# A change to a kernel

A Trainium2 kernel in raw Bass. Each change is traced through the code before it is run; then its result is given, and at the end why.

## The inputs

From the reference program:

~~~python
kernel_name = 'mk_seq_preln_d2_jaxref_r4_984b71'
~~~

The reference program's inputs, by name, type and shape:

~~~text
L0_attn_x: float32 [8, 1024, 256]
L0_attn_gamma1: float32 [256]
L0_attn_beta1: float32 [256]
L0_attn_wq: float32 [256, 16, 16]
L0_attn_wk: float32 [256, 16, 16]
L0_attn_wv: float32 [256, 16, 16]
L0_attn_wo: float32 [16, 16, 256]
L0_attn_w1: float32 [256, 1024]
L0_attn_b1: float32 [1024]
L0_attn_w2: float32 [1024, 256]
L0_attn_b2: float32 [256]
L0_ffn_Win: float32 [256, 64]
L0_ffn_bin_: float32 [64]
L0_ffn_W1: float32 [64, 16]
L0_ffn_b1: float32 [64, 16]
L0_ffn_W2: float32 [64, 16]
L0_ffn_b2: float32 [64]
L0_ffn_Wout: float32 [64, 256]
L0_ffn_bout: float32 [256]
L1_attn_Wq: float32 [256, 256]
L1_attn_bq: float32 [256]
L1_attn_Wl: float32 [256, 64]
L1_attn_bl: float32 [64]
L1_attn_Wk: float32 [64, 256]
L1_attn_bk: float32 [256]
L1_attn_Wv: float32 [64, 256]
L1_attn_bv: float32 [256]
L1_attn_Wo: float32 [256, 256]
L1_attn_bo: float32 [256]
L1_ffn_Wg: float32 [8, 256, 256]
L1_ffn_Wu: float32 [8, 256, 256]
L1_ffn_Wd: float32 [8, 256, 256]
L1_ffn_Wr: float32 [256, 8]
L1_ffn_temperature: float32 [1]
~~~

## The kernel

This version passes the check below. Parts that the changes do not touch are left out, as marked.

~~~python
# ... lines 1 to 4 stand in the diff
ALU = mybir.AluOpType
ACT = mybir.ActivationFunctionType
F32 = mybir.dt.float32
F16 = mybir.dt.float16
AX_X = mybir.AxisListType.X
P = 128
BATCH, TOKENS, D = 8, 1024, 256
TT = TOKENS // P
NB = 512
IB = TOKENS // NB
KC = D // P
HEADS, DH = 16, 16
# ... lines 17 to 20 left out
LATENT = 64
EXPERTS, EI = 8, 256
ET = EI // P
# ... lines 24 to 35 stand in the diff
SCALE = DH ** -0.5
ZONE_CENTER = 1.0 / math.e
ZONE_LOWER = 0.5 - math.log(4.0 / 3.0)
ZONE_UPPER = 0.5
class Signal:
    def __init__(self, sem, per_batch, at_start=0):
        self.sem, self.per_batch, self.at_start = sem, per_batch, at_start
    def at(self, b, n):
        return b * self.per_batch + self.at_start + n
def build(nc, a, out):
    nc.disable_value_cache = True
    ctx = ExitStack()
    with ctx:
        def sb(name, shape, dt=F32):
            return ctx.enter_context(nc.sbuf_tensor(name, shape, dt))
        def signal(name, per_batch=1, at_start=0):
            return Signal(ctx.enter_context(nc.semaphore(name)), per_batch, at_start)
        def split_weight(name, shape):
            return sb(name + "_hi", shape, F16), sb(name + "_lo", shape, F16)
# ... lines 55 to 59 left out
        wq1 = split_weight("wq1", [P, KC, D])
        wk1 = split_weight("wk1", [LATENT, D])
# ... lines 62 to 78 left out
        bq = sb("bq", [P, KC])
        bk = sb("bk", [P, KC])
        bl = sb("bl", [LATENT, 1])
# ... lines 82 to 87 left out
        ident16 = sb("ident16", [P, P], F16)
        head_mask = sb("head_mask", [P, 2, P])
        ones_tok = sb("ones_tok", [P, P])
        before = sb("before", [P, EXPERTS, EXPERTS])
        eps = sb("eps", [P, 2, TT // 2])
        neg_half = sb("neg_half", [P, TT // 2])
        x_tok = sb("x_tok", [P, TT, D])
        r0 = sb("r0", [P, 2 * TT * D])
# ... lines 96 to 112 stand in the diff
            return region[:, start:start + size].rearrange(pattern, **kw)
        y_tok = view(r0, 0, TT * D, "p (t d) -> p t d", d=D)
        n_tok = view(r0, TT * D, TT * D, "p (t d) -> p t d", d=D)
        probs = view(r0, 0, P_SLOTS * NB, "p (s n) -> p s n", n=NB)
        kv_tok = view(r1, 0, TT * 2 * D, "p (t n) -> p t n", n=2 * D)
        v_aug = view(r1, 0, TT * HEADS * 32, "p (t h c) -> p t h c", h=HEADS, c=32)
        h_ff = view(r2, 0, FT * NB, "p (f n) -> p f n", n=NB)
        attT0 = view(r2, 0, KC * TOKENS, "p (c n) -> p c n", c=KC)
        den0 = view(r2, 2048, 2 * NB, "p (s n) -> p s n", n=NB)
        gtmp = view(r2, 3072, 2 * NB, "p (s n) -> p s n", n=NB)
# ... lines 123 to 143 stand in the diff
        hi_split = signal("hi_split")
        lo_split = signal("lo_split")
        setup_step = signal("setup_step")
# ... lines 147 to 185 left out
        k1_full = signal("k1_full", 4)
        k1_hi_done = signal("k1_hi_done", 4)
        k1_lo_done = signal("k1_lo_done", 4)
        q1_full = signal("q1_full", 4)
        q1_hi_done = signal("q1_hi_done", 4)
        q1_lo_done = signal("q1_lo_done", 4)
# ... lines 192 to 211 stand in the diff
        route_step = signal("route_step", ROUTE_STEPS)
        route_exp = signal("route_exp", 3)
        gate_full = signal("gate_full", EXPERTS * 4)
# ... lines 215 to 218 left out
        moe_done = signal("moe_done", EXPERTS * TT, at_start=1)
        stored = signal("stored", 64, at_start=1)
        def stage(region, start, rows, shape):
            n = math.prod(shape)
            names = "abc"[:len(shape)]
            v = region[0:rows, start:start + n]
# ... lines 225 to 229 left out
        st_kv = stage(r3, 2048, P, [KC, 2 * D])
# ... lines 231 to 260 left out
        plain_loads = [
# ... lines 262 to 267 left out
            (b1[:], column(dr["L0_attn_b1"], P)), (bq[:], column(dr["L1_attn_bq"], P)),
            (bk[:], column(dr["L1_attn_bk"], P)), (bl[:], column(dr["L1_attn_bl"], LATENT)),
# ... lines 270 to 272 left out
        for s in range(2):
            rows = slice(s * M0, (s + 1) * M0)
            plain_loads += [
                (bin2[rows, :], column(dr["L0_ffn_bin_"], M0)),
                (w1p[rows, :], halves(w1p, dr["L0_ffn_W1"])[s]), (b1p[rows, :], halves(b1p, dr["L0_ffn_b1"])[s]),
                (w2p[rows, :], halves(w2p, dr["L0_ffn_W2"])[s]),
            ]
        zeroed_loads = [(wo1[32 * c:32 * c + DH, :, :],
                         dr["L1_attn_Wo"].rearrange("(g c r) n -> c r g n", g=GROUPS, c=GH)[c])
                        for c in range(GH)]
        zeroed_loads.append((wo1[DH:DH + 1, 0, :], dr["L1_attn_bo"].rearrange("(a n) -> a n", a=1)))
        zeroed_loads.append((b2p[0:M0, :], column(dr["L0_ffn_b2"], M0)))
        N_LOADS = sum(len(x[0]) for x in split_plan) + len(plain_loads) + len(zeroed_loads)
# ... lines 286 to 291 stand in the diff
            for loads, _, _ in split_plan:
                for dst, src in loads:
                    sp.dma_start(dst, src).then_inc(weights_loaded.sem, 16)
            with nc.allow_non_contiguous_dma(reason="a few KB of per-partition vectors, once"):
                for dst, src in plain_loads:
                    sp.dma_start(dst, src).then_inc(weights_loaded.sem, 16)
            sp.wait_ge(setup_step.sem, 2)
            with nc.allow_non_contiguous_dma(reason="one of them is a per-partition vector"):
# ... lines 300 to 325 stand in the diff
            pool.memset(b2p[:], 0.0).then_inc(setup_step.sem, 1)
# ... lines 327 to 339 stand in the diff
                               pattern=[[-1, EXPERTS], [1, EXPERTS]], channel_multiplier=0)\
                .then_inc(setup_step.sem, 1)
            mask = head_mask[:].rearrange("p a (h d) -> p a h d", d=DH)
# ... lines 343 to 354 stand in the diff
                for s in range(2):
                    half = slice(s * TT // 2, (s + 1) * TT // 2)
                    pool.wait_ge(stats_done.sem, stats_done.at(b, norm * TT + (s + 1) * TT // 2))
                    pool.tensor_tensor(var_eps[:, half], mv[:, half, 1], eps[:, which_eps, :], ALU.add)\
                        .then_inc(eps_added.sem, 1)
                    pool.wait_ge(eps_added.sem, eps_added.at(b, norm * 2 + s + 1))
                    pool.tensor_tensor(rstd[:, half], var_eps[:, half], neg_half[:], ALU.pow)\
                        .then_inc(rstd_done.sem, 1)
            with pool.Fori(0, BATCH) as b:
                pool.wait_ge(moe_done.sem, moe_done.at(b, 0))
                for s in range(2):
                    half = slice(s * TT // 2, (s + 1) * TT // 2)
                    pool.dma_start(x_tok[:, half, :], x_view[b, :, half, :]).then_inc(x_loaded.sem, 16)
# ... lines 368 to 372 left out
                pool.memset(v_aug[:, :, :, DH:32], 1.0).then_inc(v_ones_done.sem, 1)
                rstds(b, 3, 0)
                pool.wait_ge(norm_done.sem, norm_done.at(b, 4 * TT))
                pool.tensor_tensor(x_tok[:], x_tok[:], bout_all[:].unsqueeze(1).to_broadcast([P, TT, D]),
# ... lines 377 to 380 left out
        def _(act):
            act.wait_ge(weights_loaded.sem, 16 * N_LOADS)
            for _, staged, (hi, _) in split_plan:
                act.activation(hi[:], staged, ACT.Copy).then_inc(hi_split.sem, 1)
            def xT_his(b, n, affine):
                for k in range(4):
# ... lines 387 to 392 left out
                    else:
                        act.activation(dst, bank[XT_BANK[n] + k][:], ACT.Copy).then_inc(xT_hi_done.sem, 1)
            with act.Fori(0, BATCH) as b:
                xT_his(b, 0, True)
                xT_his(b, 1, True)
                for i in range(IB):
                    for f in range(FT):
# ... lines 400 to 403 left out
                        act.activation(h_ff[:, f, :], bank[4 + f % 4][:], ACT.Gelu, bias=b1[:, f:f + 1])\
# ... lines 405 to 411 left out
                for i in range(IB):
                    act.wait_ge(s_full.sem, s_full.at(b, i + 1))
                    act.activation(s_dup[:, i * NB:(i + 1) * NB], bank[4 + i][:], ACT.Identity, bias=bin2[:])\
                        .then_inc(s_done.sem, 1)
                act.wait_ge(s_done.sem, s_done.at(b, 2))
                for k in range(PAIRS):
                    if k >= 2:
                        act.wait_ge(g_done.sem, g_done.at(b, k - 1))
                    act.activation(relu_s[:, k % 2, :], s_dup, ACT.Relu, bias=b1p[:, k:k + 1],
                                   scale=w1p[:, k:k + 1]).then_inc(relu_done.sem, 1)
                xT_his(b, 3, False)
                for i in range(IB):
# ... lines 424 to 465 stand in the diff
                act.wait_ge(route_step.sem, route_step.at(b, ROUTE_DIST))
                act.activation(rt[:, 6], rt[:, 5], ACT.Exp, scale=-1.0 / 0.1).then_inc(route_exp.sem, 1)
                act.activation(rt[:, 7], rt[:, 5], ACT.Exp, scale=-1.0 / 0.3).then_inc(route_exp.sem, 1)
# ... lines 469 to 475 left out
        def _(pe):
            pe.wait_ge(lo_split.sem, N_SPLIT)
            pe.wait_ge(consts_made.sem, 1)
            def split_product(out_ap, stationary, moving):
                chunks = stationary[1]
                terms = [(c, ps, pm) for c in range(chunks) for ps, pm in ((0, 0), (1, 0), (0, 1))]
                for k, (c, ps, pm) in enumerate(terms):
                    last = pe.matmul(out_ap, stationary[0](ps, c), moving(pm, c),
                                     start=(k == 0), stop=(k == len(terms) - 1))
                return last
# ... lines 486 to 493 left out
            def cols(w, lo, hi):
                return (lambda part, c: w[part][:, c, lo:hi], KC)
            def x_cols(lo, hi):
                return lambda part, c: xT[part][:, c, lo:hi]
            with pe.Fori(0, BATCH) as b:
                transposes(b, 1, 0)
                for t in range(TT):
# ... lines 501 to 503 left out
                    split_product(bank[4 + t % 4][:],
                                  (lambda part, c: xT[part][:, c, t * P:(t + 1) * P], KC),
                                  lambda part, c: wkv0[part][:, c, :]).then_inc(kv_full.sem, 1)
                for k in range(4):
                    m, i = divmod(k, IB)
                    split_product(bank[k][:], cols(wq0, m * P, (m + 1) * P),
                                  x_cols(i * NB, (i + 1) * NB)).then_inc(q_full.sem, 1)
# ... lines 511 to 539 left out
                for i in range(IB):
                    pe.wait_ge(xT_lo_done.sem, xT_lo_done.at(b, 8))
                    for f in range(FT):
# ... lines 543 to 545 left out
                        split_product(bank[4 + f % 4][:], cols(w1, f * P, (f + 1) * P),
                                      x_cols(i * NB, (i + 1) * NB)).then_inc(h_full.sem, 1)
# ... lines 548 to 557 left out
                for i in range(IB):
                    pe.wait_ge(xT_lo_done.sem, xT_lo_done.at(b, 8 + 2 * (i + 1)))
                    split_product(bank[4 + i][:], cols(win, 0, 2 * M0),
                                  x_cols(i * NB, (i + 1) * NB)).then_inc(s_full.sem, 1)
# ... lines 562 to 570 left out
                for i in range(IB):
                    pe.wait_ge(xT_lo_done.sem, xT_lo_done.at(b, 12 + 2 * (i + 1)))
# ... lines 573 to 586 stand in the diff
                        at = (2 * tp + t) * P
                        last = split_product(bank[4 + tp][:, t * D:(t + 1) * D],
                                             (lambda part, c: latT[part][:, at:at + P], 1),
                                             lambda part, c: wv1[part][:])
                    last.then_inc(v1_full.sem, 1)
                pe.wait_ge(q1_lo_done.sem, q1_lo_done.at(b, 4))
# ... lines 593 to 657 stand in the diff
                            at = (2 * tp + t) * P
                            last = pe.matmul(bank[tp][:, t * D:(t + 1) * D], oT[:, g, at:at + P], wo1[:, g, :],
                                             start=(g == 0), stop=(g == GROUPS - 1))
# ... lines 661 to 663 left out
                for t in range(TT):
                    pe.wait_ge(xT_lo_done.sem, xT_lo_done.at(b, 16 + 2 * (t // 4 + 1)))
                    last = split_product(bank[0][:, t * EXPERTS:(t + 1) * EXPERTS],
                                         (lambda part, c: xT[part][:, c, t * P:(t + 1) * P], KC),
                                         lambda part, c: wr[part][:, c, :])
                last.then_inc(route_full.sem, 1)
                def gate_up(e):
                    for k in range(4):
                        m, i = divmod(k, IB)
# ... lines 673 to 675 left out
                        for w, at, sig in ((wg, 4, gate_full), (wu, 5, up_full)):
                            split_product(bank[at + 2 * (j % 2)][:],
                                          (lambda part, c: w[part][:, e, c, m * P:(m + 1) * P], KC),
                                          x_cols(i * NB, (i + 1) * NB)).then_inc(sig.sem, 1)
# ... lines 680 to 699 left out
        def _(dve):
            dve.wait_ge(consts_made.sem, 1)
            for k, (_, staged, (hi, lo)) in enumerate(split_plan):
                dve.wait_ge(hi_split.sem, k + 1)
# ... lines 704 to 712 stand in the diff
                for s in range(2):
                    half = range(s * TT // 2, (s + 1) * TT // 2)
                    for t in half:
                        dve.wait_ge(ready.sem, ready.at(b, math.ceil((t + 1) * per_tile)))
                        dve.bn_stats(bn[:, t, :], src[:, t, :]).then_inc(bn_done.sem, 1)
                    dve.wait_ge(bn_done.sem, bn_done.at(b, n * TT + half[-1] + 1))
                    carry_wait()
                    for t in half:
                        dve.bn_aggr(mv[:, t, :], bn[:, t, :]).then_inc(stats_done.sem, 1)
                for t in range(TT):
                    if t % 4 == 0:
                        dve.wait_ge(rstd_done.sem, rstd_done.at(b, n * 2 + t // 4 + 1))
                    dve.tensor_scalar(dst[:, t, :], src[:, t, :], mv[:, t, 0:1], rstd[:, t:t + 1],
                                      ALU.subtract, ALU.mult).then_inc(norm_done.sem, 1)
            def xT_los(b, n, affine):
                for k in range(4):
                    i, c = divmod(k, KC)
                    src = bank[XT_BANK[n] + k][:]
                    at = slice(i * NB, (i + 1) * NB)
                    dve.wait_ge(xT_hi_done.sem, xT_hi_done.at(b, 4 * n + k + 1))
                    if affine:
                        if k >= 2:
                            dve.wait_ge(xT_lo_done.sem, xT_lo_done.at(b, 4 * n + k - 1))
                        dve.tensor_scalar(gtmp[:, k % 2, :], src, gamma[:, c:c + 1], beta[:, c:c + 1],
                                          ALU.mult, ALU.add).then_inc(xT_affine.sem, 1)
# ... lines 738 to 741 left out
            with dve.Fori(0, BATCH) as b:
# ... lines 743 to 756 left out
                for m in range(KC):
                    dve.wait_ge(kvs_full.sem, kvs_full.at(b, m + 1))
                    dve.tensor_tensor(kvsB[:, m], bank[4 + m][:, 0:2 * P].rearrange("p (a n) -> p a n", a=2),
                                      head_mask[:], ALU.mult).then_inc(kvs_done.sem, 1)
                for k in range(4):
# ... lines 762 to 767 left out
                    dve.tensor_tensor(attT0[:, m, i * NB:(i + 1) * NB], bank[2 * (k % 2)][:],
                                      den0[:, k % 2, :], ALU.mult).then_inc(att0_done.sem, 1)
# ... lines 770 to 782 left out
                for n in range(4):
                    pair = slice(2 * n, 2 * n + 2)
# ... lines 785 to 789 left out
                for k in range(PAIRS):
                    dve.wait_ge(relu_done.sem, relu_done.at(b, k + 1))
                    if k == 0:
                        dve.tensor_scalar(g_acc, relu_s[:, 0, :], w2p[:, 0:1], b2p[:], ALU.mult, ALU.add)\
# ... lines 794 to 796 left out
                    dve.scalar_tensor_tensor(out=g_acc, in0=relu_s[:, k % 2, :], scalar=w2p[:, k:k + 1],
                                             in1=g_acc, op0=ALU.mult, op1=ALU.add).then_inc(g_done.sem, 1)
                dve.wait_ge(x_bout_done.sem, x_bout_done.at(b, 1))
                for tp in range(4):
                    pair = slice(2 * tp, 2 * tp + 2)
                    dve.wait_ge(fo_full.sem, fo_full.at(b, tp + 1))
                    dve.tensor_tensor(x_tok[:, pair, :], bank[tp][:].rearrange("p (t d) -> p t d", d=D),
                                      x_tok[:, pair, :], ALU.add).then_inc(x2_done.sem, 1)
                norm(b, 4, x_tok, n_tok, x2_done, 0.5)
                xT_los(b, 3, False)
                for i in range(IB):
                    at = slice(i * NB, (i + 1) * NB)
                    dve.wait_ge(lat_hi_done.sem, lat_hi_done.at(b, i + 1))
# ... lines 810 to 819 stand in the diff
                                                 in1=hi[:, m, at], op0=ALU.add, op1=ALU.subtract)\
                           .then_inc(lo_done.sem, 1)
                for tp in range(4):
                    dve.wait_ge(v1_full.sem, v1_full.at(b, tp + 1))
                    dve.tensor_tensor(v_aug[:, 2 * tp:2 * tp + 2, :, 0:DH],
# ... lines 825 to 871 stand in the diff
                    dve.tensor_tensor(x_tok[:, pair, :], bank[tp][:].rearrange("p (t d) -> p t d", d=D),
                                      x_tok[:, pair, :], ALU.add).then_inc(x3_done.sem, 1)
# ... lines 874 to 881 left out
                def per_expert(v):
                    return v.unsqueeze(2).to_broadcast([P, TT, EXPERTS])
# ... lines 884 to 886 left out
                step(dve.tensor_scalar(z, bank[0][:, 0:TT * EXPERTS].rearrange("p (t e) -> p t e", e=EXPERTS),
                                       rtemp[:], None, ALU.mult))
# ... lines 889 to 928 left out
                def hidden(e):
                    for k in range(4):
# ... lines 931 to 934 left out
                        dve.tensor_tensor(h_moe[:, e % 2, m, i * NB:(i + 1) * NB], silu[:, j % 2, :],
                                          bank[5 + 2 * (j % 2)][:], ALU.mult).then_inc(hmoe_done.sem, 1)
                def weigh(e):
                    for t in range(TT):
# ... lines 939 to 942 left out
                        dve.scalar_tensor_tensor(out=moe_acc[:, t, :], in0=bank[t // 2][:, (t % 2) * D:(t % 2 + 1) * D],
                                                 scalar=route_w[:, t, e:e + 1],
                                                 in1=(moe_acc if e else x_tok)[:, t, :],
                                                 op0=ALU.mult, op1=ALU.add).then_inc(moe_done.sem, 1)
# ... lines 947 to 975 left out
~~~

## The check

Each version is built for the chip and then run in the instruction-level simulator with its race detector on. The run must end, and the outputs must be finite and agree with the reference within bounds. A version can fail by a data race, a semaphore race, a deadlock, NaN or inf, wrong values, a read of memory that it has not written, or a refusal by the build. The simulator fills memory that was never written with NaN and refuses most reads of bytes that still belong to an earlier tile. The race detector takes semaphore waits and drains, with what follows from them, as order. Queue order serves between TensorE's matmuls and transposes, except in the row-tile case below; on another engine it does not order a compute instruction's write after an earlier compute instruction's read, whatever the distance. It also counts as data races, when nothing orders them, two engines on one PSUM bank and 32-partition quadrant, reads included; two matmuls from different row tiles of one tiling mode into one bank and quadrant; and two Pool instructions in which different Q7 cores both read or both write the same 16 partitions, the cores being counted from each operand's start partition. A wait on an engine's compute instruction covers its earlier compute instructions. Most reads of SBUF or PSUM bytes last written under another tensor's name are refused, padding included.

## Change 1, to the kernel above

~~~diff
--- before.py
+++ after.py
@@ -1,4 +1,5 @@
 import math
+import struct
 from contextlib import ExitStack
 import concourse.bass as bass
 from concourse import mybir
@@ -24,12 +25,12 @@
 GROUPS, GH = 4, 4
 HALF = 64
 SPLIT_ROWS = 3 * DH
-STACK_ROWS = SPLIT_ROWS + 2
 MAX_UNIT = 256.0
+PAIR_OF_UNITS = 0x5C005C00
+UNITS = GROUPS * IB
 P_SLOTS = 8
-BURST = GH
-BURSTS = TT * IB
-MAX_TILES = TT * GH * IB
+BURSTS = TT
+MAX_TILES = (TT // IB) * GH * IB
 AHEAD = MAX_TILES + 12
 NORMS = 6
 ROUTE_STEPS = 28
@@ -96,17 +97,20 @@
         r1 = sb("r1", [P, 4096])
         r2 = sb("r2", [P, 4096])
         r3 = sb("r3", [P, 4096])
-        xT = (sb("xT_hi", [P, KC, TOKENS], F16), sb("xT_lo", [P, KC, TOKENS], F16))
+        xT_both = sb("xT", [P, 2, KC, TOKENS], F16)
+        xT = (xT_both[:, 0], xT_both[:, 1])
         qs = sb("q_stack", [P, 2, GH, TOKENS], F16)
         ks = sb("k_stack", [P, 2, GH, TOKENS], F16)
         bn = sb("bn", [P, TT, 6])
         mv = sb("mv", [P, TT, 2])
         var_eps = sb("var_eps", [P, TT])
         rstd = sb("rstd", [P, TT])
-        row_max = sb("row_max", [P, 2, TT, GH, IB])
-        head_max = sb("head_max", [P, TT, GH])
-        m16 = sb("m16", [P, TT, GH, 2], F16)
-        mT = sb("mT", [2 * GH, TOKENS], F16)
+        row_max = sb("row_max", [P, 2, TT // IB, GH, IB])
+        head_max = sb("head_max", [P, TT // IB, GH])
+        m16 = sb("m16", [P, TT // IB, GH, 2], F16)
+        mT = sb("mT", [2 * GH, NB], F16)
+        max_rows = sb("max_rows", [P, GH])
+        zero_cell = sb("zero_cell", [P, 1])
         rt = sb("route", [P, 12, TT, EXPERTS])
         rt1 = sb("route_sums", [P, 6, TT])
         def view(region, start, size, pattern, **kw):
@@ -123,21 +127,23 @@
         s_dup = r2[:, 0:TOKENS]
         relu_s = view(r2, 1024, 2 * TOKENS, "p (s n) -> p s n", s=2)
         g_acc = r2[:, 3072:4096]
-        qkT = [r2[:, 1024 * k:1024 * (k + 1)].bitcast(F16).rearrange("p (c n) -> p c n", c=KC)
-               for k in range(4)]
-        qT_hi, qT_lo, kT_hi, kT_lo = qkT
-        den1 = view(r2, 0, 2 * TOKENS, "p (s n) -> p s n", s=2)
+        qT_hi, qT_lo, kT_hi, kT_lo = [r3[:, 1024 * k:1024 * (k + 1)].bitcast(F16)
+                                      .rearrange("p (c n) -> p c n", c=KC) for k in range(4)]
+        latT = [r2[0:LATENT, 512 * k:512 * (k + 1)].bitcast(F16) for k in range(2)]
+        den1 = view(r2, 0, 2 * NB, "p (s n) -> p s n", s=2)
+        late_words = {2: xT_both[:].bitcast(F32).rearrange("p a c n -> p (a c n)"), 3: r2[:, 2048:4096]}
+        k_stack = [ks[:, 0], ks[:, 1]] + [late_words[g].bitcast(F16).rearrange("p (h n) -> p h n", h=GH)
+                                          for g in (2, 3)]
         h_moe = view(r2, 0, 2 * ET * TOKENS, "p (s m n) -> p s m n", s=2, m=ET)
         qpT = view(r3, 0, KC * TOKENS, "p (c n) -> p c n", c=KC)
         t1 = view(r3, 0, TT * D, "p (t d) -> p t d", d=D)
         add1 = view(r3, 2048, TT * D, "p (t d) -> p t d", d=D)
-        latT = [r3[0:LATENT, 512 * k:512 * (k + 1)].bitcast(F16) for k in range(2)]
         oT = view(r3, 0, GROUPS * TOKENS, "p (g n) -> p g n", g=GROUPS)
         moe_acc = view(r3, 0, TT * D, "p (t d) -> p t d", d=D)
         silu = view(r3, 2048, 2 * NB, "p (s n) -> p s n", n=NB)
         pairs = [view(r3, 3072 + 512 * k, 512, "p (t e f) -> p t e f", e=EXPERTS, f=EXPERTS)
                  for k in range(2)]
-        wait_cell = sb("wait_cell", [P, 3])
+        wait_cell = sb("wait_cell", [P, 4])
         kvsB = view(r3, 2048, KC * 2 * P, "p (c a n) -> p c a n", c=KC, a=2)
         bank = [ctx.enter_context(nc.psum_tensor(f"bank{k}", [P, NB], F32)) for k in range(8)]
         weights_loaded = signal("weights_loaded")
@@ -192,20 +198,23 @@
         v1_full = signal("v1_full", 4)
         v1_done = signal("v1_done", 4)
         v_ones_done = signal("v_ones_done", 1)
-        stack_loaded = [signal(f"stack_loaded{s}", 16 * 6 * GH) for s in range(2)]
-        rows_full = signal("rows_full", GROUPS * MAX_TILES)
-        rows_max_done = signal("rows_max_done", GROUPS * MAX_TILES)
-        max_step = signal("max_step", 2 * GROUPS)
-        m16_done = signal("m16_done", GROUPS)
-        mT_full = signal("mT_full", GROUPS)
-        mT_done = signal("mT_done", GROUPS)
-        m_loaded = signal("m_loaded", 16 * GH * GROUPS)
-        cols_full = signal("cols_full", GROUPS * BURSTS * BURST)
-        exp_done = signal("exp_done", GROUPS * BURSTS * BURST)
-        av_done = signal("av_done", GROUPS * BURSTS)
-        o_done = signal("o_done", 2 * GROUPS)
-        den_step = signal("den_step", 2 * GROUPS)
-        att1_done = signal("att1_done", GROUPS)
+        late_slots_ready = signal("late_slots_ready", 4)
+        q_loaded = [signal(f"q_loaded{slot}", 16 * 2 * 3 * GH) for slot in range(2)]
+        k_loaded = [signal(f"k_loaded{g}", 16 * 3 * GH) for g in range(GROUPS)]
+        rows_full = signal("rows_full", UNITS * MAX_TILES)
+        rows_max_done = signal("rows_max_done", UNITS * MAX_TILES)
+        max_step = signal("max_step", 2 * UNITS)
+        m16_done = signal("m16_done", UNITS)
+        mT_full = signal("mT_full", UNITS)
+        mT_done = signal("mT_done", UNITS)
+        m_loaded = signal("m_loaded", 16 * UNITS)
+        m_cleared = signal("m_cleared", 16 * GROUPS, at_start=1)
+        cols_full = signal("cols_full", UNITS * BURSTS * GH)
+        exp_done = signal("exp_done", UNITS * BURSTS * GH)
+        av_done = signal("av_done", UNITS * BURSTS)
+        o_done = signal("o_done", UNITS)
+        den_step = signal("den_step", 2 * UNITS)
+        att1_done = signal("att1_done", UNITS)
         o1_full = signal("o1_full", 4)
         x3_done = signal("x3_done", 4)
         route_full = signal("route_full", 1)
@@ -286,6 +295,26 @@
         N_SPLIT = len(split_plan)
         x_view = dr["L0_attn_x"].rearrange("b (t p) d -> b p t d", p=P)
         out_view = out.rearrange("b (t p) d -> b p t d", p=P)
+        def stack_rows(g, hh, part):
+            row, at = HALF * (g % 2) + DH * hh, HALF * (g // 2) + DH * part
+            return slice(row, row + DH), slice(at, at + DH)
+        def load_q(eng, g):
+            for hh in range(GH):
+                for part in range(3):
+                    rows, at = stack_rows(g, hh, part)
+                    eng.dma_start(qs[at, g % 2, hh, :], (qT_hi, qT_lo, qT_hi)[part][rows, g // 2, :])\
+                       .then_inc(q_loaded[g % 2].sem, 16)
+        def load_k(eng, g):
+            for hh in range(GH):
+                for part in range(3):
+                    rows, at = stack_rows(g, hh, part)
+                    eng.dma_start(k_stack[g][at, hh, :], (kT_hi, kT_hi, kT_lo)[part][rows, g // 2, :])\
+                       .then_inc(k_loaded[g].sem, 16)
+        def load_maxima(eng, u):
+            g, ib = divmod(u, IB)
+            at = HALF * (g // 2) + SPLIT_ROWS
+            eng.dma_start(qs[at:at + 2 * GH, g % 2, :, ib * NB:(ib + 1) * NB],
+                          mT[:].unsqueeze(1).to_broadcast([2 * GH, GH, NB])).then_inc(m_loaded.sem, 16)
         block = ctx.enter_context(nc.Block())
         @block.sync
         def _(sp):
@@ -300,26 +329,32 @@
                 for dst, src in zeroed_loads:
                     sp.dma_start(dst, src).then_inc(weights_loaded.sem, 16)
             with sp.Fori(0, BATCH) as b:
+                sp.wait_ge(m_cleared.sem, m_cleared.at(b, 0))
+                sp.wait_ge(k1_lo_done.sem, k1_lo_done.at(b, 2))
+                load_k(sp, 0)
+                sp.wait_ge(q1_lo_done.sem, q1_lo_done.at(b, 2))
+                load_q(sp, 1)
                 sp.wait_ge(q1_lo_done.sem, q1_lo_done.at(b, 4))
+                load_q(sp, 3)
+                load_k(sp, 1)
                 sp.wait_ge(k1_lo_done.sem, k1_lo_done.at(b, 4))
-                for s in range(2):
-                    for hh in range(GH):
-                        rows = slice(HALF * s + DH * hh, HALF * s + DH * (hh + 1))
-                        for part, (q_src, k_src) in enumerate(((qT_hi, kT_hi), (qT_lo, kT_hi), (qT_hi, kT_lo))):
-                            at = slice(HALF * s + DH * part, HALF * s + DH * (part + 1))
-                            sp.dma_start(qs[at, :, hh, :], q_src[rows, :, :]).then_inc(stack_loaded[s].sem, 16)
-                            sp.dma_start(ks[at, :, hh, :], k_src[rows, :, :]).then_inc(stack_loaded[s].sem, 16)
+                sp.wait_ge(late_slots_ready.sem, late_slots_ready.at(b, 4))
+                load_k(sp, 2)
+                load_k(sp, 3)
+                for u in range(1, UNITS):
+                    sp.wait_ge(mT_done.sem, mT_done.at(b, u + 1))
+                    load_maxima(sp, u)
+                sp.wait_ge(exp_done.sem, exp_done.at(b, UNITS * BURSTS * GH))
                 for g in range(GROUPS):
-                    sp.wait_ge(mT_done.sem, mT_done.at(b, g + 1))
-                    for hh in range(GH):
-                        at = HALF * (g % 2) + SPLIT_ROWS
-                        sp.dma_start(qs[at:at + 2, g // 2, hh, :], mT[2 * hh:2 * hh + 2, :])\
-                          .then_inc(m_loaded.sem, 16)
+                    at = HALF * (g // 2) + SPLIT_ROWS
+                    sp.dma_start(qs[at:at + 2 * GH, g % 2], qs[at + 2 * GH:at + 4 * GH, g % 2])\
+                      .then_inc(m_cleared.sem, 16)
                 for tp in range(4):
                     sp.wait_ge(moe_done.sem, moe_done.at(b, (EXPERTS - 1) * TT + 2 * tp + 2))
                     sp.dma_start(out_view[b, :, 2 * tp:2 * tp + 2, :], moe_acc[:, 2 * tp:2 * tp + 2, :])\
                       .then_inc(stored.sem, 16)
             sp.wait_ge(stored.sem, BATCH * stored.per_batch + stored.at_start)
+            sp.wait_ge(m_cleared.sem, BATCH * m_cleared.per_batch + m_cleared.at_start)
         @block.gpsimd
         def _(pool):
             pool.memset(wo1[:], 0.0).then_inc(setup_step.sem, 1)
@@ -327,13 +362,29 @@
             pool.memset(ident[:], 0.0).then_inc(setup_step.sem, 1)
             pool.memset(head_mask[:], 1.0).then_inc(setup_step.sem, 1)
             pool.memset(before[:], 0.0).then_inc(setup_step.sem, 1)
-            pool.memset(ks[:], MAX_UNIT).then_inc(setup_step.sem, 1)
+            pool.memset(ks[:], 0.0).then_inc(setup_step.sem, 1)
             pool.memset(qs[:], 0.0).then_inc(setup_step.sem, 1)
             pool.memset(ones_tok[:], 1.0).then_inc(setup_step.sem, 1)
             pool.memset(eps[:, 0, :], 1e-5).then_inc(setup_step.sem, 1)
             pool.memset(eps[:, 1, :], 1e-6).then_inc(setup_step.sem, 1)
             pool.memset(neg_half[:], -0.5).then_inc(setup_step.sem, 1)
-            pool.wait_ge(setup_step.sem, 11)
+            pool.memset(zero_cell[:], 0.0).then_inc(setup_step.sem, 1)
+            pair = float(struct.unpack("f", struct.pack("I", PAIR_OF_UNITS))[0])
+            pool.memset(max_rows[:], pair).then_inc(setup_step.sem, 1)
+            pool.wait_ge(setup_step.sem, 13)
+            for s in range(2):
+                half = max_rows[HALF * s:HALF * (s + 1), :]
+                pool.affine_select(out=half, in_=half, compare_op=ALU.is_ge, fill=0.0, base=-SPLIT_ROWS,
+                                   pattern=[[-2, GH]], channel_multiplier=1).then_inc(setup_step.sem, 1)
+            pool.wait_ge(setup_step.sem, 15)
+            for s in range(2):
+                half = max_rows[HALF * s:HALF * (s + 1), :]
+                pool.affine_select(out=half, in_=half, compare_op=ALU.is_ge, fill=0.0, base=SPLIT_ROWS + 1,
+                                   pattern=[[2, GH]], channel_multiplier=-1).then_inc(setup_step.sem, 1)
+            pool.wait_ge(setup_step.sem, 17)
+            for slot in range(2):
+                pool.tensor_copy(ks[0:HALF, slot].bitcast(F32), max_rows[0:HALF, :].unsqueeze(2)
+                                 .to_broadcast([HALF, GH, TOKENS // 2])).then_inc(setup_step.sem, 1)
             pool.affine_select(out=ident[:], in_=ident[:], compare_op=ALU.not_equal, fill=1.0, base=0,
                                pattern=[[-1, P]], channel_multiplier=1).then_inc(setup_step.sem, 1)
             pool.affine_select(out=before[:], in_=before[:], compare_op=ALU.is_ge, fill=1.0, base=0,
@@ -343,12 +394,12 @@
             pool.affine_select(out=mask, in_=mask, compare_op=ALU.is_ge, fill=0.0, base=0,
                                pattern=[[0, 2], [-DH, P // DH], [0, DH]], channel_multiplier=1)\
                 .then_inc(setup_step.sem, 1)
-            pool.wait_ge(setup_step.sem, 14)
+            pool.wait_ge(setup_step.sem, 22)
             pool.affine_select(out=mask, in_=mask, compare_op=ALU.is_ge, fill=0.0, base=DH - 1,
                                pattern=[[0, 2], [DH, P // DH], [0, DH]], channel_multiplier=-1)\
                 .then_inc(setup_step.sem, 1)
             pool.tensor_copy(ident16[:], ident[:]).then_inc(setup_step.sem, 1)
-            pool.wait_ge(setup_step.sem, 16)
+            pool.wait_ge(setup_step.sem, 24)
             pool.wait_ge(weights_loaded.sem, 16 * N_LOADS)
             pool.memset(eps[:, 0, :], 1e-5).then_inc(consts_made.sem, 1)
             def rstds(b, norm, which_eps):
@@ -424,42 +475,62 @@
                     act.wait_ge(lat_full.sem, lat_full.at(b, i + 1))
                     act.activation(latT[0][:, i * NB:(i + 1) * NB], bank[i][0:LATENT, :], ACT.Identity,
                                    bias=bl[:]).then_inc(lat_hi_done.sem, 1)
-                for k in range(4):
-                    m, i = divmod(k, IB)
-                    act.wait_ge(k1_full.sem, k1_full.at(b, k + 1))
-                    act.activation(kT_hi[:, m, i * NB:(i + 1) * NB], bank[4 + k][:], ACT.Identity,
-                                   bias=bk[:, m:m + 1]).then_inc(k1_hi_done.sem, 1)
-                for k in range(4):
-                    m, i = divmod(k, IB)
-                    act.wait_ge(q1_full.sem, q1_full.at(b, k + 1))
-                    act.activation(qT_hi[:, m, i * NB:(i + 1) * NB], bank[k][:], ACT.Identity,
-                                   bias=bq[:, m:m + 1]).then_inc(q1_hi_done.sem, 1)
-                def maxima_to_rows(g):
-                    act.wait_ge(mT_full.sem, mT_full.at(b, g + 1))
-                    if g:
-                        act.wait_ge(m_loaded.sem, m_loaded.at(b, 16 * GH * g))
-                    act.activation(mT[:], bank[5][:].bitcast(F16)[0:2 * GH, :], ACT.Copy)\
+                for m in range(KC):
+                    for k in (2 * m, 2 * m + 1):
+                        i = k % IB
+                        act.wait_ge(k1_full.sem, k1_full.at(b, k + 1))
+                        act.activation(kT_hi[:, m, i * NB:(i + 1) * NB], bank[4 + k][:], ACT.Identity,
+                                       bias=bk[:, m:m + 1]).then_inc(k1_hi_done.sem, 1)
+                    for k in (2 * m, 2 * m + 1):
+                        i = k % IB
+                        act.wait_ge(q1_full.sem, q1_full.at(b, k + 1))
+                        act.activation(qT_hi[:, m, i * NB:(i + 1) * NB], bank[k][:], ACT.Identity,
+                                       bias=bq[:, m:m + 1]).then_inc(q1_hi_done.sem, 1)
+                act.wait_ge(m_cleared.sem, m_cleared.at(b, 0))
+                act.wait_ge(q1_lo_done.sem, q1_lo_done.at(b, 2))
+                load_q(act, 0)
+                act.wait_ge(q1_lo_done.sem, q1_lo_done.at(b, 4))
+                load_q(act, 2)
+                for g in (2, 3):
+                    words = late_words[g]
+                    act.activation(words[0:HALF, :], zero_cell[0:HALF, :].to_broadcast([HALF, 2048]),
+                                   ACT.Copy).then_inc(late_slots_ready.sem, 1)
+                    act.activation(words[HALF + 32:P, :].rearrange("p (h n) -> p h n", h=GH),
+                                   max_rows[HALF + 32:P, :].unsqueeze(2).to_broadcast([32, GH, 512]),
+                                   ACT.Copy).then_inc(late_slots_ready.sem, 1)
+                def maxima_to_rows(u):
+                    act.wait_ge(mT_full.sem, mT_full.at(b, u + 1))
+                    if u:
+                        act.wait_ge(m_loaded.sem, m_loaded.at(b, 16 * u))
+                    act.activation(mT[:], bank[5][:].bitcast(F16)[0:2 * GH, 0:NB], ACT.Copy)\
                         .then_inc(mT_done.sem, 1)
-                def out_of_group(g):
-                    for i in range(IB):
-                        act.wait_ge(av_done.sem, av_done.at(b, BURSTS * (g + 1)))
-                        act.activation(oT[:, g, i * NB:(i + 1) * NB], bank[6 + i][:], ACT.Copy)\
-                            .then_inc(o_done.sem, 1)
+                def out_of_unit(u):
+                    g, ib = divmod(u, IB)
+                    act.wait_ge(av_done.sem, av_done.at(b, BURSTS * (u + 1)))
+                    if u == 0:
+                        for slot in range(2):
+                            act.wait_ge(q_loaded[slot].sem, q_loaded[slot].at(b, 16 * 2 * 3 * GH))
+                        for q in range(GROUPS):
+                            act.wait_ge(k_loaded[q].sem, k_loaded[q].at(b, 16 * 3 * GH))
+                    act.activation(oT[:, g, ib * NB:(ib + 1) * NB], bank[6 + ib][:], ACT.Copy)\
+                        .then_inc(o_done.sem, 1)
                 maxima_to_rows(0)
-                for n in range(GROUPS * BURSTS):
-                    g, r = divmod(n, BURSTS)
-                    if r == BURSTS - 2 and g + 1 < GROUPS:
-                        maxima_to_rows(g + 1)
+                act.wait_ge(mT_done.sem, mT_done.at(b, 1))
+                load_maxima(act, 0)
+                for n in range(UNITS * BURSTS):
+                    u, r = divmod(n, BURSTS)
+                    if r == BURSTS - 2 and u + 1 < UNITS:
+                        maxima_to_rows(u + 1)
                     for hh in range(GH):
-                        tile = n * BURST + hh
+                        tile = n * GH + hh
                         act.wait_ge(cols_full.sem, cols_full.at(b, tile + 1))
                         if n >= 2 and hh == 0:
                             act.wait_ge(av_done.sem, av_done.at(b, n - 1))
                         act.activation(probs[:, tile % P_SLOTS, :], bank[2 + tile % 3][:], ACT.Exp,
                                        scale=SCALE).then_inc(exp_done.sem, 1)
-                    if r == 0 and g:
-                        out_of_group(g - 1)
-                out_of_group(GROUPS - 1)
+                    if r == 0 and u:
+                        out_of_unit(u - 1)
+                out_of_unit(UNITS - 1)
                 xT_his(b, 4, False)
                 act.wait_ge(route_step.sem, route_step.at(b, ROUTE_Z))
                 act.activation(rt[:, 1], rt[:, 0], ACT.Exp, scale=-1.0).then_inc(route_exp.sem, 1)
@@ -573,14 +644,13 @@
                     split_product(bank[i][0:LATENT, :], (lambda part, c: wl[part][:, c, :], KC),
                                   x_cols(i * NB, (i + 1) * NB)).then_inc(lat_full.sem, 1)
                 pe.wait_ge(lat_lo_done.sem, lat_lo_done.at(b, 2))
-                for k in range(4):
-                    m, i = divmod(k, IB)
-                    split_product(bank[4 + k][:], (lambda part, c: wk1[part][:, m * P:(m + 1) * P], 1),
-                                  lambda part, c: latT[part][:, i * NB:(i + 1) * NB]).then_inc(k1_full.sem, 1)
-                for k in range(4):
-                    m, i = divmod(k, IB)
-                    split_product(bank[k][:], cols(wq1, m * P, (m + 1) * P),
-                                  x_cols(i * NB, (i + 1) * NB)).then_inc(q1_full.sem, 1)
+                for m in range(KC):
+                    for i in range(IB):
+                        split_product(bank[4 + 2 * m + i][:], (lambda part, c: wk1[part][:, m * P:(m + 1) * P], 1),
+                                      lambda part, c: latT[part][:, i * NB:(i + 1) * NB]).then_inc(k1_full.sem, 1)
+                    for i in range(IB):
+                        split_product(bank[2 * m + i][:], cols(wq1, m * P, (m + 1) * P),
+                                      x_cols(i * NB, (i + 1) * NB)).then_inc(q1_full.sem, 1)
                 for tp in range(4):
                     pe.wait_ge(k1_lo_done.sem, k1_lo_done.at(b, tp + 1))
                     for t in range(2):
@@ -593,65 +663,66 @@
                 pe.wait_ge(v1_done.sem, v1_done.at(b, 4))
                 pe.wait_ge(v_ones_done.sem, v_ones_done.at(b, 1))
                 def row_tile(n):
-                    g, r = divmod(n, MAX_TILES)
-                    it, hh, jb = r // (GH * IB), (r // IB) % GH, r % IB
-                    lo = HALF * (g % 2)
-                    if r == 0 and g < 2:
-                        pe.wait_ge(stack_loaded[g % 2].sem, stack_loaded[g % 2].at(b, 16 * 6 * GH))
+                    u, r = divmod(n, MAX_TILES)
+                    g, ib = divmod(u, IB)
+                    it, hh, jb = (TT // IB) * ib + r // (GH * IB), (r // IB) % GH, r % IB
+                    if r == 0 and ib == 0:
+                        pe.wait_ge(q_loaded[g % 2].sem, q_loaded[g % 2].at(b, 16 * 2 * 3 * GH))
+                        pe.wait_ge(k_loaded[g].sem, k_loaded[g].at(b, 16 * 3 * GH))
                     if n >= 2:
                         pe.wait_ge(rows_max_done.sem, rows_max_done.at(b, n - 1))
-                    pe.matmul(bank[n % 2][:], qs[lo:lo + SPLIT_ROWS, g // 2, hh, it * P:(it + 1) * P],
-                              ks[lo:lo + SPLIT_ROWS, g // 2, hh, jb * NB:(jb + 1) * NB],
+                    pe.matmul(bank[n % 2][:], qs[:, g % 2, hh, it * P:(it + 1) * P],
+                              k_stack[g][:, hh, jb * NB:(jb + 1) * NB],
                               start=True, stop=True).then_inc(rows_full.sem, 1)
-                def maxima(g):
-                    pe.wait_ge(m16_done.sem, m16_done.at(b, g + 1))
-                    if g:
-                        pe.wait_ge(mT_done.sem, mT_done.at(b, g))
-                    for it in range(TT):
+                def maxima(u):
+                    pe.wait_ge(m16_done.sem, m16_done.at(b, u + 1))
+                    if u:
+                        pe.wait_ge(mT_done.sem, mT_done.at(b, u))
+                    for it in range(TT // IB):
                         last = pe.transpose(bank[5][:].bitcast(F16)[0:2 * GH, it * P:(it + 1) * P],
                                             m16[:, it].rearrange("p h s -> p (h s)"), ident16[:])
                     last.then_inc(mT_full.sem, 1)
                 def column_tile(n, hh):
-                    g, r = divmod(n, BURSTS)
-                    jt, ib = divmod(r, IB)
-                    lo = HALF * (g % 2)
-                    tile = n * BURST + hh
+                    u, jt = divmod(n, BURSTS)
+                    g, ib = divmod(u, IB)
+                    tile = n * GH + hh
                     if tile >= 3:
                         pe.wait_ge(exp_done.sem, exp_done.at(b, tile - 2))
-                    pe.matmul(bank[2 + tile % 3][:], ks[lo:lo + STACK_ROWS, g // 2, hh, jt * P:(jt + 1) * P],
-                              qs[lo:lo + STACK_ROWS, g // 2, hh, ib * NB:(ib + 1) * NB],
+                    pe.matmul(bank[2 + tile % 3][:], k_stack[g][:, hh, jt * P:(jt + 1) * P],
+                              qs[:, g % 2, hh, ib * NB:(ib + 1) * NB],
                               start=True, stop=True).then_inc(cols_full.sem, 1)
                 def values(n):
-                    g, r = divmod(n, BURSTS)
-                    jt, ib = divmod(r, IB)
-                    if r == 0 and g:
-                        pe.wait_ge(o_done.sem, o_done.at(b, 2 * g))
-                    pe.wait_ge(exp_done.sem, exp_done.at(b, (n + 1) * BURST))
+                    u, jt = divmod(n, BURSTS)
+                    g, ib = divmod(u, IB)
+                    if jt == 0 and u >= 2:
+                        pe.wait_ge(o_done.sem, o_done.at(b, u - 1))
+                    pe.wait_ge(exp_done.sem, exp_done.at(b, (n + 1) * GH))
                     for hh in range(GH):
                         last = pe.matmul(bank[6 + ib][32 * hh:32 * hh + 32, :], v_aug[:, jt, GH * g + hh, :],
-                                         probs[:, (n * BURST + hh) % P_SLOTS, :], start=(jt == 0),
+                                         probs[:, (n * GH + hh) % P_SLOTS, :], start=(jt == 0),
                                          stop=(jt == TT - 1))
                     last.then_inc(av_done.sem, 1)
+                pe.wait_ge(m_cleared.sem, m_cleared.at(b, 0))
                 for n in range(AHEAD):
                     row_tile(n)
                     if n == MAX_TILES + 5:
                         maxima(0)
-                for n in range(GROUPS * BURSTS):
-                    g, r = divmod(n, BURSTS)
+                for n in range(UNITS * BURSTS):
+                    u, r = divmod(n, BURSTS)
                     if r == 0:
-                        pe.wait_ge(m_loaded.sem, m_loaded.at(b, 16 * GH * (g + 1)))
-                    if r == BURSTS - 2 and g + 1 < GROUPS:
-                        maxima(g + 1)
+                        pe.wait_ge(m_loaded.sem, m_loaded.at(b, 16 * (u + 1)))
+                    if r == BURSTS - 2 and u + 1 < UNITS:
+                        maxima(u + 1)
                     for hh in range(GH):
                         column_tile(n, hh)
-                        if AHEAD + 4 * n + hh < GROUPS * MAX_TILES:
+                        if AHEAD + 4 * n + hh < UNITS * MAX_TILES:
                             row_tile(AHEAD + 4 * n + hh)
                     if n:
                         values(n - 1)
-                values(GROUPS * BURSTS - 1)
-                pe.wait_ge(rows_max_done.sem, rows_max_done.at(b, GROUPS * MAX_TILES))
-                pe.wait_ge(exp_done.sem, exp_done.at(b, GROUPS * BURSTS * BURST))
-                pe.wait_ge(att1_done.sem, att1_done.at(b, GROUPS))
+                values(UNITS * BURSTS - 1)
+                pe.wait_ge(rows_max_done.sem, rows_max_done.at(b, UNITS * MAX_TILES))
+                pe.wait_ge(exp_done.sem, exp_done.at(b, UNITS * BURSTS * GH))
+                pe.wait_ge(att1_done.sem, att1_done.at(b, UNITS))
                 for tp in range(4):
                     for t in range(2):
                         for g in range(GROUPS):
@@ -704,9 +775,10 @@
                 dve.tensor_tensor(lo[:], staged, hi[:], ALU.subtract).then_inc(lo_split.sem, 1)
             dve.memset(wait_cell[:, 1:2], 0.0).then_inc(moe_done.sem, moe_done.at_start)
             dve.memset(wait_cell[:, 2:3], 0.0).then_inc(stored.sem, stored.at_start)
+            dve.memset(wait_cell[:, 3:4], 0.0).then_inc(m_cleared.sem, m_cleared.at_start)
             dve.reciprocal(rtemp[:], temp_all[:]).then_inc(setup_step.sem, 1)
             dve.wait_ge(lo_split.sem, N_SPLIT)
-            dve.wait_ge(setup_step.sem, 17)
+            dve.wait_ge(setup_step.sem, 25)
             def carry_wait():
                 dve.memset(wait_cell[:, 0:1], 0.0)
             def norm(b, n, src, dst, ready, per_tile):
@@ -810,10 +882,11 @@
                     dve.scalar_tensor_tensor(out=latT[1][:, at], in0=bank[i][0:LATENT, :], scalar=bl[:],
                                              in1=latT[0][:, at], op0=ALU.add, op1=ALU.subtract)\
                        .then_inc(lat_lo_done.sem, 1)
-                for hi, lo, bias, first, hi_done, lo_done in ((kT_hi, kT_lo, bk, 4, k1_hi_done, k1_lo_done),
-                                                              (qT_hi, qT_lo, bq, 0, q1_hi_done, q1_lo_done)):
-                    for k in range(4):
-                        m, i = divmod(k, IB)
+                for m, (hi, lo, bias, first, hi_done, lo_done) in [
+                        (m, x) for m in range(KC) for x in ((kT_hi, kT_lo, bk, 4, k1_hi_done, k1_lo_done),
+                                                            (qT_hi, qT_lo, bq, 0, q1_hi_done, q1_lo_done))]:
+                    for i in range(IB):
+                        k = 2 * m + i
                         at = slice(i * NB, (i + 1) * NB)
                         dve.wait_ge(hi_done.sem, hi_done.at(b, k + 1))
                         dve.scalar_tensor_tensor(out=lo[:, m, at], in0=bank[first + k][:], scalar=bias[:, m:m + 1],
@@ -825,47 +898,42 @@
                                       bank[4 + tp][:].rearrange("p (t h c) -> p t h c", t=2, c=DH),
                                       bv_all[:].rearrange("p (h c) -> p h c", c=DH).unsqueeze(1)
                                       .to_broadcast([P, 2, HEADS, DH]), ALU.add).then_inc(v1_done.sem, 1)
-                def group_maxima(g):
-                    dve.wait_ge(rows_max_done.sem, rows_max_done.at(b, MAX_TILES * (g + 1)))
-                    if g:
-                        dve.wait_ge(mT_full.sem, mT_full.at(b, g))
-                    dve.tensor_reduce(head_max[:], row_max[:, g % 2], AX_X, ALU.max).then_inc(max_step.sem, 1)
-                    dve.wait_ge(max_step.sem, max_step.at(b, 2 * g + 1))
+                def unit_maxima(u):
+                    dve.wait_ge(rows_max_done.sem, rows_max_done.at(b, MAX_TILES * (u + 1)))
+                    if u:
+                        dve.wait_ge(mT_full.sem, mT_full.at(b, u))
+                    dve.tensor_reduce(head_max[:], row_max[:, u % 2], AX_X, ALU.max).then_inc(max_step.sem, 1)
+                    dve.wait_ge(max_step.sem, max_step.at(b, 2 * u + 1))
                     dve.tensor_scalar(m16[:, :, :, 0], head_max[:], -1.0 / MAX_UNIT, None, ALU.mult)\
                        .then_inc(max_step.sem, 1)
-                    dve.wait_ge(max_step.sem, max_step.at(b, 2 * g + 2))
+                    dve.wait_ge(max_step.sem, max_step.at(b, 2 * u + 2))
                     dve.scalar_tensor_tensor(out=m16[:, :, :, 1], in0=head_max[:], scalar=-1.0 / MAX_UNIT,
                                              in1=m16[:, :, :, 0], op0=ALU.mult, op1=ALU.subtract)\
                        .then_inc(m16_done.sem, 1)
-                def normalise(g):
-                    dve.wait_ge(o_done.sem, o_done.at(b, 2 * g + 2))
-                    if g:
-                        dve.wait_ge(att1_done.sem, att1_done.at(b, g))
+                def normalise(u):
+                    g, ib = divmod(u, IB)
+                    o = oT[:, g, ib * NB:(ib + 1) * NB]
+                    dve.wait_ge(o_done.sem, o_done.at(b, u + 1))
+                    if u:
+                        dve.wait_ge(att1_done.sem, att1_done.at(b, u))
                     carry_wait()
-                    dve.stream_shuffle(den1[:, 0, :], oT[:, g, :], mask=[DH] * 32).then_inc(den_step.sem, 1)
-                    dve.wait_ge(den_step.sem, den_step.at(b, 2 * g + 1))
+                    dve.stream_shuffle(den1[:, 0, :], o, mask=[DH] * 32).then_inc(den_step.sem, 1)
+                    dve.wait_ge(den_step.sem, den_step.at(b, 2 * u + 1))
                     dve.reciprocal(den1[:, 1, :], den1[:, 0, :]).then_inc(den_step.sem, 1)
-                    dve.wait_ge(den_step.sem, den_step.at(b, 2 * g + 2))
-                    dve.tensor_tensor(oT[:, g, :], oT[:, g, :], den1[:, 1, :], ALU.mult)\
-                       .then_inc(att1_done.sem, 1)
-                for s in range(2):
-                    dve.wait_ge(stack_loaded[s].sem, stack_loaded[s].at(b, 16 * 6 * GH))
-                for n in range(GROUPS * MAX_TILES):
-                    g, r = divmod(n, MAX_TILES)
+                    dve.wait_ge(den_step.sem, den_step.at(b, 2 * u + 2))
+                    dve.tensor_tensor(o, o, den1[:, 1, :], ALU.mult).then_inc(att1_done.sem, 1)
+                for n in range(UNITS * MAX_TILES):
+                    u, r = divmod(n, MAX_TILES)
                     it, hh, jb = r // (GH * IB), (r // IB) % GH, r % IB
                     dve.wait_ge(rows_full.sem, rows_full.at(b, n + 1))
-                    if r == 0 and g >= 2:
-                        dve.wait_ge(m16_done.sem, m16_done.at(b, g - 1))
-                    dve.tensor_reduce(row_max[:, g % 2, it, hh, jb:jb + 1], bank[n % 2][:], AX_X, ALU.max)\
+                    if r == 0 and u >= 2:
+                        dve.wait_ge(m16_done.sem, m16_done.at(b, u - 1))
+                    dve.tensor_reduce(row_max[:, u % 2, it, hh, jb:jb + 1], bank[n % 2][:], AX_X, ALU.max)\
                        .then_inc(rows_max_done.sem, 1)
                     if r == MAX_TILES - 1:
-                        group_maxima(g)
-                    for done in range(GROUPS):
-                        if n == AHEAD + 4 * (BURSTS * (done + 1) + 2):
-                            normalise(done)
-                for g in range(GROUPS):
-                    if AHEAD + 4 * (BURSTS * (g + 1) + 2) >= GROUPS * MAX_TILES:
-                        normalise(g)
+                        unit_maxima(u)
+                for u in range(UNITS):
+                    normalise(u)
                 for tp in range(4):
                     pair = slice(2 * tp, 2 * tp + 2)
                     dve.wait_ge(o1_full.sem, o1_full.at(b, tp + 1))
~~~

### Trace

1. Hunks in order.
- Imports and constants: `struct`; UNITS=8, BURSTS=8, MAX_TILES=4·4·2=32, AHEAD=44.
- Tensors: `xT_both` merges the two xT; `row_max`, `head_max`, `m16`, `mT` halve; `max_rows`, `zero_cell` are new.
- Views: q/k splits move from r2 to r3, `latT` from r3 to r2[0:64, 0:1024], `den1` shrinks to r2[0:1024]; the k stacks of groups 2 and 3 lie in xT and r2[2048:4096].
- Signals: `q_loaded`, `k_loaded`, `late_slots_ready`, `m_cleared`; counts go per unit.
- SP: loads spread by group, maxima per unit, a clear of the maxima rows.
- Pool: `max_rows` built and copied into `ks`; setup counts change.
- ACT: k/q interleaved by m, `load_q`, late-slot fills, units instead of groups.
- PE: same interleave, K=128 matmuls, units.
- DVE: `m_cleared` start, interleaved lo splits, unit maxima, all `normalise` calls last.

2. Do the setup counts agree? The memsets give 11, then `zero_cell` and `max_rows` 13: `wait_ge(..., 13)`. Two selects give 15, two more 17, two copies 19, `ident` 20, `before` 21, first mask 22: wait 22. Second mask and `ident16` give 24: wait 24. DVE's reciprocal, behind `consts_made`, gives the 25 that DVE waits for. The operands starting at partition 64 use other Q7 cores than the full-height memset, but waits 13, 15 and 17 stand between the dependent passes. Counts close.

3. Is `max_rows` the intended mask? First select keeps p ≥ 48+2h, second p ≤ 49+2h, per half. 0x5C005C00 is a finite fp32 (about 1.4e17) holding two fp16 256.0. Copies fp32 to fp32 keep the bits. `mT` row 2h+s holds the negated maximum over 256 and its residual; `mT` goes to rows 48..55 of the group's half in every head, and in that half k head h has 256 only at rows 48+2h and 49+2h. The sum is −max for the right head.

4. Does K=128 add stray terms? Group 0: `ks[:,0]` has k in rows 0..47, units in 48..55 and zero in 64..127, so q of group 2 above meets zeros. Group 2: `words[0:HALF]` is zeroed, rows 96..127 take `max_rows`, and the DMA fills 64..111 after `late_slots_ready` 4. Every row is written: 64..95 by DMA, 96..111 first filled and then loaded, 112..127 by ACT. q is finite on all rows: memset zero at setup, and both groups of a slot are loaded, since the wait is 16·2·3·4=384. No NaN times zero.

5. Are xT and r2 free when ACT fills them? ACT has waited `q1_full` 4, the last xT read of this stage, and `q1_lo_done` 4 on DVE, which lies after `xT_los(b, 3)`. r2[2048:4096] held `g_acc`, `relu_s` and `gtmp`; `fo_full`, x2, norm 4 and the transposes lie between them and here. Afterwards `xT_his(b, 4)` overwrites group 2's keys: ACT has waited for the last `cols_full`, which covers PE's earlier matmuls, and `k_loaded` in `out_of_unit(0)`. DVE's lo half follows `xT_hi_done`. `h_moe` follows `gate_full`, later on PE. Safe.

6. r3: may ACT overwrite q/k by `oT`? At u=0 it waits both `q_loaded` and all four `k_loaded`, so every DMA has read. The earlier r3 users include `t1` and `add1`, which are used on lines left out; the chain x_bout, x2, norm 4, transposes, `k1_full` precedes the first new write. `latT` in r2[0:1024] replaces `s_dup`, whose ACT reads are behind `relu_done` and the same chain. `den1` follows `v1_done`, hence PE's last `latT` read. That also covers the removed DVE `stack_loaded` wait: no load reads r2[0:1024] any more.

7. Do the loads read finished chunks? `load_k(0)` and `load_k(1)` read chunk 0 after `k1_lo_done` 2; `load_q(1)` and `load_q(0)` after `q1_lo_done` 2; `load_q(3)` and `load_q(2)` after 4; `load_k(2)` and `load_k(3)` after `k1_lo_done` 4. DVE waited `hi_done` before each lo, so hi is covered. The order k, q by m is the same on PE, ACT and DVE; no cycle.

8. `load_maxima(u)` beside PE's reads of all partitions of `qs`. Unit 0 writes slot 0, columns 0..511: its row tiles are done, through `m16_done`, `mT_full`, `mT_done`. Row tile 128 (unit 4) reads those columns too; 44+4n=128 at n=21, in unit 2, past PE's `m_loaded` 16. In general n=8u+21, after the wait of unit u. For u=4 the readers in unit 0 precede the transposes `maxima(4)` on PE. Units u and u+1 of one group differ in columns. Closed.

9. `m_loaded` takes increments from ACT (u=0) and SP. Can two be in flight? `mT_done` of unit 1 needs ACT's wait `m_loaded` 16, so SP issues only then. The Trainium skill's warning about two DMAs on one semaphore (DMA page) is met: one at a time. `mT` is overwritten only after that wait.

10. `m_cleared`: 1 from DVE, 64 per batch. The clears copy rows 56..63 of the group's half, still zero, onto its rows 48..55 after `exp_done` 256, hence after all PE reads and all `m_loaded`. SP, ACT and PE each wait at(b, 0) before batch b's loads or row tiles, and before the clears of batch b can be issued. So no later increment meets an early wait. The final SP wait is 8·64+1.

11. Deadlock by counts. Prologue: `maxima(0)` comes after row tile 37; that tile needs `rows_max_done` 36, which DVE reaches past `unit_maxima(0)`. In unit u at n=8u+6 the issued tiles are 44+32u+24=32u+68, above the 32u+64 needed for unit u+1. At u=0 that is 68 against 64; u=3 gives 164 against 160; at u=6 all 256 are out. `unit_maxima(u+1)` waits `mT_full` u+1, from `maxima(u)`, already issued. ACT's `maxima_to_rows(u+1)` at r=6 follows exps that PE needs no more for the transposes. DVE's late `normalise` holds nobody: PE's `values` waits `o_done`, ACT's, and PE asks `att1_done` only afterwards.

12. PSUM. Rows use banks 0..1, columns 2..4 with `exp_done` tile−2, transposes bank 5 under `mT_done`, values banks 6+ib. Unit 2 reuses bank 6 after `o_done` 1, unit 7 bank 7 after `o_done` 6; ACT reads one while PE fills the other. Four transposes write 512 fp16 columns, as read. v1 into bank 4+tp waits `k1_lo_done` tp+1, which covers DVE and ACT. All row and column matmuls now span K=128, so different row tiles do not meet. No collision.

13. Operands: ACT starts at partitions 0 and 96, broadcast inputs are fp32 SBUF, Pool touches SBUF only, DMAs on ACT and SP copy without cast. `row_max[..., it]` has it in 0..3, and reuse of a parity waits `m16_done` u−1. Legal. SBUF shrinks on the whole.

14. Weighing: every count, slot and overlap closed. The riskiest new access is the load of maxima into `qs` beside full-height row tiles, closed by `pe.wait_ge(m_loaded.sem, m_loaded.at(b, 16 * (u + 1)))`; next is `oT` over the q/k splits, closed by the `q_loaded` and `k_loaded` waits in `out_of_unit`. What remains is the left-out use of `add1` and `t1`. The forecast is a pass.

Verdict before the run: it passes the check (chance of passing: 84 in 100).

### Result

The version passed the check.

## Why change 1 passed

A near version failed with a semaphore race:

~~~text
SemaphoreRace: The program ends on core 0 but no engine of the core is ordered after these semaphore increments. Wait for each on core 0 before the program ends (a plain Pool drain also waits for Pool's own DMAs):
  semaphore $166 m_cleared: SP (I-250) (incremented it to 465), SP (I-251) (incremented it to 481), SP (I-252) (incremented it to 497), SP (I-253) (incremented it to 513)
~~~

From that version to this one:

~~~diff
--- before.py
+++ after.py
@@ -355,4 +355,5 @@
                       .then_inc(stored.sem, 16)
             sp.wait_ge(stored.sem, BATCH * stored.per_batch + stored.at_start)
+            sp.wait_ge(m_cleared.sem, BATCH * m_cleared.per_batch + m_cleared.at_start)
         @block.gpsimd
         def _(pool):
~~~

The riskiest addition is the clear of the maxima rows: in each batch SP issues four copies in `qs`, each with `.then_inc(m_cleared.sem, 16)`. Inside the loop, batch b+1 waits for them: SP, ACT and PE all use `m_cleared.at(b, 0)`, which is 64·b+1. After the last batch no such wait follows, so the final four increments would be left open.

The line that keeps this right is `sp.wait_ge(m_cleared.sem, BATCH * m_cleared.per_batch + m_cleared.at_start)`, which is 8·64+1 = 513. The near version lacks only this line. Its message names SP's four increments, to 465, 481, 497 and 513: the start value 1, seven batches of 64 to 449, then four times 16. Waiting for `stored` does not cover them: the near version has that wait, and its message still lists all four.

The deciding rule comes from the message: some engine of the core must be ordered after every DMA's semaphore increment before the program ends. Between batches the copies are ordered on both sides: `sp.wait_ge(exp_done.sem, exp_done.at(b, UNITS * BURSTS * GH))` precedes them, and the three waits on `m_cleared` follow.

On a chip. No chip run of this version is shown, and a pass in the simulator leaves that open.

The trace in hindsight. Step 10 decided it: it ends on the wait for 8·64+1, the very line the near version lacks, though it states it in passing without saying what its absence would do.

Step 11 is loose but its counts hold: 32u+68 against 32u+64. Step 8's tile 128 at n=21 recounts correctly.

The result settles the doubt left in step 14 about `t1` and `add1`: the simulator found no race there. Step 6 rested on left-out lines for those two views, and step 5 partly for the chain through norm 4.

To carry over. When a change adds DMAs whose semaphore is waited for only at the top of the next loop trip, check that some engine also waits for the last trip's full count before the program ends.
